# A change to a kernel

A Trainium2 kernel in Tile for eight cores. Each change is traced through the code before it is run; then its result is given, and at the end why.

## The inputs

From the reference program:

~~~python
kernel_name = 'mk_xattn_ffn_d2_seqx_r4_c03969'
~~~

The reference program's inputs, by name, type and shape, before any split over the cores:

~~~text
x: bfloat16 [64, 128, 256]
ctx_1024: bfloat16 [64, 128, 256]
L0_xattn_igate_w: bfloat16 [4, 768]
L0_xattn_igate_b: bfloat16 [4]
L0_xattn_fgate_w: bfloat16 [4, 768]
L0_xattn_fgate_b: bfloat16 [4]
L0_xattn_out_w: bfloat16 [256]
L0_ffn_weight: bfloat16 [256, 256]
L1_xattn_Wq: bfloat16 [256, 256]
L1_xattn_Wkv: bfloat16 [256, 512]
L1_ffn_w_gate: bfloat16 [1024, 256]
L1_ffn_w_up: bfloat16 [1024, 256]
L1_ffn_w_down: bfloat16 [256, 1024]
~~~

## The kernel

This version passes the check below.

~~~python
import numpy as np
from concourse import mybir
from concourse.libnrt import get_dma_mask_from_physical, logical_to_physical_core_id
A = mybir.AluOpType
F = mybir.ActivationFunctionType
X = mybir.AxisListType
ET = mybir.EngineType
BF = mybir.dt.bfloat16
F32 = mybir.dt.float32
F16 = mybir.dt.float16
NB = 8
S = 128
E = 256
NH = 4
DH = 64
INNER = 1024
LN_EPS = 1e-5
NEG = -1.0e30
R16 = 1536.0
R8 = 192.0
def input_shard_spec():
    shard = (("core_a", "core_b", "hbm"), None, None)
    rows = (("core_a", "core_b", "hbm"), None)
    return {"x": shard, "ctx_1024": shard, "L1_ffn_w_gate": rows, "L1_ffn_w_up": rows,
            "L1_ffn_w_down": (None, ("core_a", "core_b", "hbm"))}
def _phys(arm, rank):
    base = arm.logical - arm.logical % 8
    return logical_to_physical_core_id(base + rank, arm.node_id_4, trn_type="TRN2")
def _mask(arm, src, dst):
    return get_dma_mask_from_physical(_phys(arm, src), _phys(arm, dst))
def kernel(tc, ins, outs):
    nc = tc.nc
    V, AC, PL, PE, SP = nc.vector, nc.scalar, nc.gpsimd, nc.tensor, nc.sync
    with tc.sbuf_pool(name="sb", bufs=1) as sb, tc.psum_pool(name="ps", bufs=1) as pp:
        def T(name, shape, dt=BF):
            return sb.tile(shape, dt, name=name)
        def R(tag, shape, dt=BF, bufs=2):
            return sb.tile(shape, dt, name=tag, tag=tag, bufs=bufs)
        def mm2(name="mm2", dt=F32):
            return pp.tile([128, 2, 512], dt, name=name, tag="A", bufs=3)
        def tp(name="tp", dt=BF):
            return pp.tile([128, 4, 128], dt, name=name, tag="B", bufs=2)
        def sm(shape, name="sm", dt=F32):
            return pp.tile(shape, dt, name=name, tag="B", bufs=2)
        x = T("x", [128, NB, E])
        c = T("c", [128, NB, E])
        xr = ins["x"].rearrange("b s e -> s b e")
        cr = ins["ctx_1024"].rearrange("b s e -> s b e")
        AC.dma_start(out=c[:, 0:4], in_=cr[:, 0:4])
        SP.dma_start(out=x[:, 0:4], in_=xr[:, 0:4])
        AC.dma_start(out=c[:, 4:8], in_=cr[:, 4:8])
        SP.dma_start(out=x[:, 4:8], in_=xr[:, 4:8])
        AC.preload_act_table_set("natural_log_exp_and_others")
        gw = T("gw", [8, 3 * E])
        SP.dma_start(out=gw[0:4], in_=ins["L0_xattn_igate_w"][:, :])
        SP.dma_start(out=gw[4:8], in_=ins["L0_xattn_fgate_w"][:, :])
        gb = T("gb", [1, 2, NH])
        for j, nm in enumerate(("L0_xattn_igate_b", "L0_xattn_fgate_b")):
            SP.dma_start(out=gb[:, j], in_=ins[nm][:].rearrange("(o h) -> o h", o=1))
        wf = T("wf", [128, 2, E])
        SP.dma_start(out=wf[:], in_=ins["L0_ffn_weight"].rearrange("(k p) i -> p k i", p=128))
        wl = T("wl", [128, 3, 2, 128])
        SP.dma_start(out=wl[:, 0].rearrange("p k i -> p (k i)"), in_=ins["L1_ffn_w_gate"][:, :])
        SP.dma_start(out=wl[:, 1].rearrange("p k i -> p (k i)"), in_=ins["L1_ffn_w_up"][:, :])
        SP.dma_start(out=wl[:, 2], in_=ins["L1_ffn_w_down"].rearrange("(k p) i -> p k i", p=128))
        wq = T("wq", [128, 2, E])
        SP.dma_start(out=wq[:], in_=ins["L1_xattn_Wq"].rearrange("(k p) i -> p k i", p=128))
        wkv = T("wkv", [128, 2, 2 * E])
        SP.dma_start(out=wkv[:], in_=ins["L1_xattn_Wkv"].rearrange("(k p) i -> p k i", p=128))
        wo = T("wo", [128, E])
        SP.dma_start(out=wo[:], in_=ins["L0_xattn_out_w"][:].rearrange("(o e) -> o e", o=1).broadcast_to([128, E]))
        idb = T("idb", [128, 128])
        PL.memset(idb[:], 0.0)
        PL.affine_select(idb[:], idb[:], pattern=[[-1, 128]], compare_op=A.not_equal,
                         fill=1.0, base=0, channel_multiplier=1)
        id32 = T("id32", [128, 128], F32)
        V.tensor_copy(id32[:], idb[:])
        idh = T("idh", [128, 128], F16)
        V.tensor_copy(idh[:], idb[:])
        cm = T("cm", [128, 128])
        V.memset(cm[:], 0.0)
        PL.affine_select(cm[:], cm[:], pattern=[[1, 128]], compare_op=A.is_ge,
                         fill=NEG, base=0, channel_multiplier=-1)
        ind = T("ind", [128, 32])
        V.memset(ind[64:128], 0.0)
        V.tensor_copy(ind[0:32], idb[0:32, 0:32])
        V.tensor_copy(ind[32:64], idb[32:64, 32:64])
        indm = T("indm", [128, 32])
        V.tensor_scalar(indm[:], ind[:], -1.0, None, A.mult)
        cen = T("cen", [128, 128])
        V.memset(cen[:], 0.0)
        V.memset(cen[0:64, 0:64], -1.0 / DH)
        V.memset(cen[64:128, 64:128], -1.0 / DH)
        V.tensor_tensor(cen[:], cen[:], idb[:], A.add)
        ones32 = T("ones32", [128, 128], F32)
        PL.memset(ones32[:], 1.0)
        oneb = T("oneb", [128, 128])
        PL.memset(oneb[:], 1.0)
        va = T("va", [128, NB, NH, DH + 1])
        PL.memset(va[:, :, :, DH:DH + 1], 1.0)
        wfa = T("wfa", [128, 2, E])
        kTa = T("kTa", [128, 2, NB, S])
        vv = T("vv", [128, NB, E + 1])
        PL.memset(vv[:, :, E:E + 1], 1.0)
        def rsqrt(dst, src, scale, bias):
            AC.activation(dst, src, F.Ln, scale=scale, bias=bias)
            AC.activation(dst, dst, F.Exp, scale=-0.5)
        def transpose_in(src, ident):
            t = tp(dt=src.dtype)
            for k in range(2):
                for b in range(2):
                    PE.transpose(t[:, k * 2 + b], src[:, b, k * 128:(k + 1) * 128], ident[:])
            return t[:].rearrange("p (k b) s -> p k b s", k=2)
        def a_copy(dst, src):
            AC.activation(dst, src, F.Copy)
        q = T("q", [128, NB, E])
        qT = T("qT", [128, 2, NB, S])
        cT = T("cT", [128, 2, NB, S])
        e8 = T("e8", [128, 32], F32)
        asp = T("asp", [128, 128])
        PL.memset(asp[64:128], 0.0)
        msp = T("msp", [128, 128])
        PL.memset(msp[64:128], 0.0)
        wsc = T("wsc", [128, 4], F32)
        wiv = T("wiv", [128, 4], F32)
        asum = T("asum", [128, 4], F32)
        alls = T("alls", [128, 8, 4], F32)
        mine = T("mine", [128, 3 * E])
        allw = T("allw", [128, 8, 3 * E])
        w1 = T("w1", [128, E])
        x1 = T("x1", [128, NB, E])
        x2 = T("x2", [128, NB, E])
        x3 = T("x3", [128, NB, E], F32)
        xqT = T("xqT", [128, 2, NB, S])
        sgx = T("sgx", [128, NB], F32)
        sux = T("sux", [128, NB], F32)
        wqT = T("wqT", [128, 2, 2, 128])
        wkT = T("wkT", [128, 2, 2, 128])
        def prologue():
            mvs, rss = [], []
            for g in range(2):
                st = T(f"st{g}", [128, 4, 6], F32)
                mv = T(f"mv{g}", [128, 4, 2], F32)
                rs = T(f"rs{g}", [128, 4], F32)
                for i in range(4):
                    V.bn_stats(st[:, i], x[:, 4 * g + i])
                for i in range(4):
                    V.bn_aggr(mv[:, i], st[:, i])
                for h in range(2):
                    sl = slice(4 * g + 2 * h, 4 * g + 2 * h + 2)
                    a_copy(cT[:, :, sl], transpose_in(c[:, sl], idb))
                rsqrt(rs[:], mv[:, :, 1], 1.0, LN_EPS)
                mvs.append(mv)
                rss.append(rs)
            gt = sm([128, 6, 8], "gt", BF)
            for k in range(6):
                PE.transpose(gt[:, k], gw[:, k * 128:(k + 1) * 128], idb[0:8, 0:8])
            gts = T("gts", [128, 6, 8], F32)
            gwt = T("gwt", [128, 4, 8])
            a_copy(gts[:], gt[:])
            jk = T("jk", [128, 512])
            for j, f in enumerate((wf[:].rearrange("p a b -> p (a b)"),) + tuple(
                    wl[:, k].rearrange("p a b -> p (a b)") for k in range(3))):
                AC.activation(jk[:, 0:f.shape[1]], f, F.Abs, accum_out=asum[:, j:j + 1])
            gps_ = mm2("gps")
            gps = gps_[:, 0, 0:64].rearrange("p (j b h) -> p j b h", j=2, b=NB)
            for g in range(2):
                for i in range(4):
                    V.tensor_scalar(q[:, 4 * g + i], x[:, 4 * g + i], mvs[g][:, i, 0:1], rss[g][:, i:i + 1],
                                    A.subtract, A.mult)
            V.tensor_copy(gwt[:, 0:2], gts[:, 0:2])
            V.tensor_tensor(gwt[:, 2:4], gts[:, 2:4], gts[:, 4:6], A.add)
            for j in range(2):
                PE.matmul(gps[:, j], lhsT=oneb[0:1], rhs=gb[:, j].unsqueeze(1).broadcast_to([1, NB, NH]),
                          start=(j == 0), stop=False, skip_group_check=True)
            for pr in range(4):
                sl = slice(2 * pr, 2 * pr + 2)
                (V.tensor_copy if pr % 2 == 0 else a_copy)(qT[:, :, sl], transpose_in(q[:, sl], idb))
            for k in (2, 3, 0, 1):
                for b in range(NB):
                    src = cT[:, k - 2, b] if k >= 2 else qT[:, k, b]
                    PE.matmul(gps[:, :, b], lhsT=src, rhs=gwt[:, k].rearrange("p (j h) -> p j h", j=2),
                              start=False, stop=(b == NB - 1 and k == 1), skip_group_check=True)
            gsb = T("gsb", [128, 64], F32)
            V.tensor_copy(gsb[:], gps_[:, 0, 0:64])
            gp = mm2("gp")[0:64, 0, 0:128]
            PE.transpose(gp, gsb[:], id32[:])
            fab = T("fab", [32, 128], F32)
            AC.activation(fab[:], gp[32:64], F.Abs)
            AC.activation(fab[:], fab[:], F.Exp, scale=-1.0)
            AC.activation(fab[:], fab[:], F.Ln, bias=1.0)
            fmn = T("fmn", [32, 128], F32)
            V.tensor_scalar(fmn[:], gp[32:64], 0.0, None, A.min)
            V.tensor_copy(wqT[:], transpose_in(wq[:], idb))
            cs = T("cs", [32, 129], F32)
            V.memset(cs[:, 0:1], 0.0)
            V.tensor_tensor_scan(cs[:, 1:129], fmn[:], fab[:], 0.0, A.add, A.subtract)
            al = T("al", [32, 128], F32)
            V.tensor_tensor(al[:], gp[0:32], cs[:, 0:128], A.subtract)
            mx = T("mx", [32, 128], F32)
            V.tensor_tensor_scan(mx[:], al[:], al[:], -3.0e38, A.max, A.max)
            centred_values(0)
            V.tensor_copy(asp[0:32], al[:])
            V.tensor_copy(msp[0:32], mx[:])
            V.tensor_tensor(asp[32:64], al[:], asp[0:32], A.subtract)
            V.tensor_tensor(msp[32:64], mx[:], msp[0:32], A.subtract)
            en = T("en", [32, 128], F32)
            V.tensor_tensor(en[:], cs[:, 1:129], mx[:], A.add)
            V.tensor_scalar(en[:], en[:], -1.0, 25.0, A.mult, A.min)
            V.tensor_copy(wkT[:], transpose_in(wkv[:, :, 0:E], idb))
            AC.activation(en[:], en[:], F.Exp)
            return en
        def thresholds(en):
            ent = mm2("ent")[:, 0, 0:32]
            PE.transpose(ent, en[:], id32[0:32, 0:32])
            AC.activation(e8[:], ent, F.Copy, scale=8.0, bias=8.0e-8)
        def centred_values(h):
            vp = mm2("vc")
            vv4 = vp[:].rearrange("p i (b j d) -> p (i b) j d", b=2, j=2)
            for b in range(4):
                for j in range(2):
                    PE.matmul(vv4[:, b, j], lhsT=cT[:, j, 4 * h + b], rhs=cen[:], start=True, stop=True)
            a_copy(va[:, 4 * h:4 * h + 4, :, 0:DH], vp[:].rearrange("p i (b h d) -> p (i b) h d", b=2, h=NH))
        def ternary(f, j):
            V.tensor_scalar(f, f, wiv[:, j:j + 1], R8, A.mult, A.add)
            V.tensor_scalar(f, f, R8 + 1.0, R8 - 1.0, A.min, A.max)
        def linear0_weights():
            tot = sm([128, 1], "tot")
            PE.matmul(tot[:], lhsT=ones32[:], rhs=asum[:, 0:1], start=True, stop=True)
            V.tensor_scalar(wsc[:, 0:1], tot[:], 1.0 / (E * E), 1e-5, A.mult, A.max)
            V.reciprocal(wiv[:, 0:1], wsc[:, 0:1])
            ternary(wf[:].rearrange("p a b -> p (a b)"), 0)
            yield
            wfm = T("wfm", [128, 2], F32)
            V.tensor_reduce(wfm[:], wf[:], axis=X.X, op=A.add)
            V.tensor_scalar(wfm[:], wfm[:], 1.0 / E, None, A.mult)
            for k in range(2):
                V.tensor_scalar(wf[:, k], wf[:, k], wfm[:, k:k + 1], wsc[:, 0:1], A.subtract, A.mult)
            yield
            V.tensor_copy(wfa[:].rearrange("p k (a o) -> p k a o", a=2), transpose_in(wf[:], idb))
        def mlp_weights(cc):
            cc.wait_inc(cc.sems[0], 16, acquire=[alls[:]])
            tot = sm([128, 8, 4], "tot2")
            PE.matmul(tot[:].rearrange("p r j -> p (r j)"), lhsT=ones32[:],
                      rhs=alls[:].rearrange("p r j -> p (r j)"), start=True, stop=True)
            wts_ = T("wts_", [128, 3], F32)
            V.tensor_reduce(wts_[:], tot[:, :, 1:4].rearrange("p r j -> p j r"), axis=X.X, op=A.add)
            V.tensor_scalar(wsc[:, 1:4], wts_[:], 1.0 / (E * INNER), 1e-5, A.mult, A.max)
            V.reciprocal(wiv[:, 1:4], wsc[:, 1:4])
            yield
            for k in range(3):
                ternary(wl[:, k].rearrange("p a b -> p (a b)"), k + 1)
            yield
            for k in range(3):
                t = tp()
                for i in range(2):
                    PE.transpose(t[:, i], wl[:, k, i], idb[:])
                V.tensor_scalar(mine[:, k * E:(k + 1) * E], t[:, 0:2].rearrange("p a b -> p (a b)"), -R8, None, A.add)
            cc.remote_dma_broadcast_einops(allw[:], mine[:], remote_sem=cc.sems[1], repeat="R p f -> S p R f")
            cc.wait_inc(cc.sems[1], 16, acquire=[allw[:]])
        def keys_values():
            gq = mm2("gq")
            g32 = T("g32", [128, 2, E], F32)
            gsum = T("gsum", [128, 2], F32)
            gT = T("gT", [128, 2, E])
            for j in range(2):
                for k in range(2):
                    PE.matmul(gq[:, j, 0:E], lhsT=wkT[:, k, j], rhs=wqT[:, k].rearrange("p a b -> p (a b)"),
                              start=(k == 0), stop=(k == 1))
                AC.activation(g32[:, j], gq[:, j, 0:E], F.Copy, scale=1.0 / 16.0, accum_out=gsum[:, j:j + 1])
            yield
            V.tensor_scalar(gsum[:], gsum[:], -1.0 / E, None, A.mult)
            for j in range(2):
                V.tensor_scalar(gT[:, j], g32[:, j], gsum[:, j:j + 1], None, A.add)
            yield
            for h in range(2):
                vp = mm2("vp")
                vpv = vp[:].rearrange("p i (b e) -> p (i b) e", b=2)
                for i in range(4):
                    for j in range(2):
                        PE.matmul(vpv[:, i], lhsT=cT[:, j, 4 * h + i], rhs=wkv[:, j, E:2 * E],
                                  start=(j == 0), stop=(j == 1))
                a_copy(vv[:, 4 * h:4 * h + 4, 0:E], vpv)
                yield
            for i in range(2):
                kp = mm2("kp")
                for hf in range(2):
                    for j in range(2):
                        PE.matmul(kp[:, hf], lhsT=gT[:, j, i * 128:(i + 1) * 128],
                                  rhs=cT[:, j, 4 * hf:4 * hf + 4].rearrange("p b s -> p (b s)"),
                                  start=(j == 0), stop=(j == 1))
                a_copy(kTa[:, i], kp[:].rearrange("p a (b s) -> p (a b) s", b=4))
                yield
        def transposed(src, name):
            t = transpose_in(src, idb)
            xT = R(name, [128, 2, 2, S])
            a_copy(xT[:], t)
            sT = R(name + "q", [128, 2, 2, S])
            AC.activation(sT[:], t, F.Square)
            su = sm([128, 2, 2], "su")
            for i in range(2):
                for j, o in enumerate((xT, sT)):
                    for k in range(2):
                        PE.matmul(su[:, j, i:i + 1], lhsT=o[:, k, i], rhs=oneb[:, 0:1], start=(k == 0), stop=(k == 1))
            m = R(name + "m", [128, 2], F32)
            z = R(name + "z", [128, 2], F32)
            V.tensor_scalar(m[:], su[:, 0], 1.0 / E, None, A.mult)
            V.tensor_tensor(m[:], m[:], m[:], A.mult)
            V.scalar_tensor_tensor(z[:], su[:, 1], 1.0 / E, m[:], A.mult, A.subtract)
            V.tensor_scalar(z[:], z[:], 0.0, None, A.max)
            return xT, z
        def sequence_pair(pr):
            bs = (2 * pr, 2 * pr + 1)
            sl = slice(2 * pr, 2 * pr + 2)
            dd = mm2("dd")
            qk = mm2("qk")
            for r in range(2):
                for i, b in enumerate(bs):
                    for j in range(2):
                        PE.matmul(qk[:, r, i * 256 + j * 128:i * 256 + (j + 1) * 128],
                                  lhsT=cT[64 * r:64 * r + 64, j, b], rhs=qT[64 * r:64 * r + 64, j, b],
                                  start=True, stop=True)
            for r in range(2):
                for i, b in enumerate(bs):
                    o2 = dd[:, r, i * 256:(i + 1) * 256]
                    PE.matmul(o2.rearrange("p (j s) -> p j s", j=2), lhsT=idb[:], rhs=cm[:].unsqueeze(1).broadcast_to([128, 2, 128]),
                              start=(i == 0), stop=False, skip_group_check=True)
                    for j in range(2):
                        row = 4 * b + 2 * j + r
                        o1 = dd[:, r, i * 256 + j * 128:i * 256 + (j + 1) * 128]
                        PE.matmul(o1, lhsT=asp[:], rhs=ind[:, row:row + 1].broadcast_to([128, 128]), start=False, stop=False, skip_group_check=True)
                        PE.matmul(o1, lhsT=indm[:, row:row + 1].broadcast_to([128, 128]), rhs=msp[:], start=False, stop=(i == 1 and j == 1), skip_group_check=True)
            de = R("r_de", [128, 2, 512])
            cc_ = R("r_cc", [128, 2, 512])
            AC.activation(de[:], dd[:], F.Exp)
            V.tensor_tensor(cc_[:], qk[:], de[:], A.mult)
            yield
            hc = R("r_hc", [128, 2, NH, DH])
            sq = R("r_sq", [128, 2, NH, DH])
            sa = R("r_sa", [128, 2, NH], F32)
            for i, b in enumerate(bs):
                hv = sm([128, NH, DH + 1], "hp")
                for h in range(NH):
                    j, r = h // 2, h % 2
                    PE.matmul(hv[:, h], lhsT=cc_[:, r, i * 256 + j * 128:i * 256 + (j + 1) * 128],
                              rhs=va[:, b, h], start=True, stop=True)
                a_copy(hc[:, i], hv[:, :, 0:DH])
                AC.activation(sa[:, i], hv[:, :, DH], F.Abs)
            AC.activation(sq[:], hc[:], F.Square)
            yield
            ss = R("r_ss", [128, 8], F32)
            nn = R("r_nn", [128, 8], F32)
            V.scalar_tensor_tensor(nn[:], sa[:].rearrange("p b h -> p (b h)"), 8.0e-8, e8[:, 8 * pr:8 * pr + 8], A.add, A.max)
            V.scalar_tensor_tensor(nn[:], nn[:], LN_EPS * DH, nn[:], A.mult, A.mult)
            V.tensor_reduce(ss[:], sq[:].rearrange("p b h d -> p (b h) d"), axis=X.X, op=A.add)
            V.tensor_tensor(nn[:], ss[:], nn[:], A.add)
            yield
            hs = R("r_hs", [128, 2, NH], F32)
            rsqrt(hs[:].rearrange("p b h -> p (b h)"), nn[:], 1.0 / DH, 0.0)
            t1 = R("r_t1", [128, 2, E])
            V.tensor_tensor(t1[:].rearrange("p b (h d) -> p b h d", h=NH), hc[:],
                            hs[:].unsqueeze(3).broadcast_to([128, 2, NH, DH]), A.mult)
            PL.tensor_tensor(t1[:], t1[:], w1[:].unsqueeze(1).broadcast_to([128, 2, E]), A.mult)
            PL.tensor_tensor(x1[:, sl], t1[:], x[:, sl], A.add)
            yield
            yield
            xT, z = transposed(x1[:, sl], "r_x1T")
            yield
            r = R("r_r1", [128, 2], F32)
            rsqrt(r[:], z[:], 1.0, LN_EPS)
            fo = sm([128, 2, E], "fo")
            for i in range(2):
                for k in range(2):
                    PE.matmul(fo[:, i], lhsT=xT[:, k, i], rhs=wfa[:, k], start=(k == 0), stop=(k == 1))
            for i in range(2):
                V.scalar_tensor_tensor(x2[:, 2 * pr + i], fo[:, i], r[:, i:i + 1], x1[:, 2 * pr + i], A.mult, A.add)
            yield
            xT, z = transposed(x2[:, sl], "r_x2T")
            yield
            r = R("r_r2", [128, 2], F32)
            rsqrt(r[:], z[:], 1.0, LN_EPS)
            sc = sm([128, 2, S], "sc")
            for i in range(2):
                for k in range(2):
                    PE.matmul(sc[:, i], lhsT=xT[:, k, i], rhs=kTa[:, k, 2 * pr + i], start=(k == 0), stop=(k == 1))
            nm = R("r_nm", [128, 2], F32)
            V.tensor_reduce(nm[:], sc[:], axis=X.X, op=A.max, negate=True)
            V.tensor_tensor(nm[:], nm[:], r[:], A.mult)
            pe_ = R("r_pe", [128, 2, S])
            for i in range(2):
                AC.activation(pe_[:, i], sc[:, i], F.Exp, scale=r[:, i:i + 1], bias=nm[:, i:i + 1])
            yield
            pt = tp()
            for i in range(2):
                PE.transpose(pt[:, i], pe_[:, i], idb[:])
            pT = R("r_pT1", [128, 2, S])
            V.tensor_copy(pT[:], pt[:, 0:2])
            yield
            av = mm2("av")
            for i in range(2):
                PE.matmul(av[:, i, 0:E + 1], lhsT=pT[:, i], rhs=vv[:, 2 * pr + i], start=True, stop=True)
            rc = R("r_rc", [128, 2], F32)
            V.reciprocal(rc[:], av[:, :, E])
            sm3 = R("r_sm3", [128, 2], F32)
            for i in range(2):
                b = 2 * pr + i
                V.scalar_tensor_tensor(x3[:, b], av[:, i, 0:E], rc[:, i:i + 1], x2[:, b], A.mult, A.add,
                                       accum_out=sm3[:, i:i + 1])
            V.tensor_scalar(sm3[:], sm3[:], -1.0 / E, None, A.mult)
            xc = R("r_xc", [128, 2, E], F32)
            for i in range(2):
                PL.tensor_scalar(xc[:, i], x3[:, 2 * pr + i], sm3[:, i:i + 1], None, A.add)
            yield
            sq3 = R("r_sq3", [128, 2], F32)
            jk = R("r_jk3", [128, E])
            for i in range(2):
                AC.activation(jk[:], x3[:, 2 * pr + i], F.Square, bias=sm3[:, i:i + 1], accum_out=sq3[:, i:i + 1])
            r3 = R("r_r3", [128, 2], F32)
            rsqrt(r3[:], sq3[:], 1.0 / E, LN_EPS)
            yield
            am = R("r_am", [128, 2], F32)
            V.tensor_reduce(am[:], xc[:], axis=X.X, op=A.max, apply_absolute_value=True)
            V.tensor_tensor(am[:], am[:], r3[:], A.mult)
            V.tensor_scalar(am[:], am[:], 1e-5, 1.0 / 127.0, A.max, A.mult)
            qs = R("r_qs", [128, 2], F32)
            V.reciprocal(qs[:], am[:])
            V.tensor_tensor(qs[:], qs[:], r3[:], A.mult)
            xq = R("r_xq", [128, 2, E], F16)
            for i in range(2):
                PL.tensor_scalar(xq[:, i], xc[:, i], qs[:, i:i + 1], R16, A.mult, A.add)
            PL.tensor_scalar(sgx[:, sl], am[:], wsc[:, 1:2], None, A.mult)
            PL.tensor_scalar(sux[:, sl], am[:], wsc[:, 2:3], None, A.mult)
            yield
            AC.activation(xqT[:, :, sl], transpose_in(xq[:], idh), F.Copy, bias=-R16)
        ys = {}
        def mlp(b):
            gg = mm2("gg")
            uu = mm2("uu")
            for dst, w in ((gg, 0), (uu, E)):
                for n in range(2):
                    for k in range(2):
                        PE.matmul(dst[:, n].rearrange("p (r o) -> p r o", r=4), lhsT=xqT[:, k, b],
                                  rhs=allw[:, 4 * n:4 * n + 4, w + k * 128:w + (k + 1) * 128],
                                  start=(k == 0), stop=(k == 1))
            sg = R("r_sg", [128, INNER])
            AC.activation(sg[:], gg[:].rearrange("p a b -> p (a b)"), F.Silu, scale=sgx[:, b:b + 1])
            yield
            p = R("r_p", [128, INNER])
            m1 = R("r_m1", [128, 1], F32)
            V.tensor_tensor_reduce(p[:], sg[:], uu[:].rearrange("p a b -> p (a b)"), sux[:, b:b + 1], 1e-5,
                                   A.mult, A.max, accum_out=m1[:])
            jn = R("r_jn", [128, INNER])
            m2 = R("r_m2", [128, 1], F32)
            V.tensor_scalar(jn[:], p[:], -1.0, m1[:], A.mult, A.max, accum_out=m2[:])
            qs = R("r_qp", [128, 1], F32)
            V.tensor_scalar(m2[:], m2[:], 1.0 / 127.0, None, A.mult)
            V.reciprocal(qs[:], m2[:])
            yc = R("r_yc", [128, 1], F32, bufs=4)
            V.tensor_scalar(yc[:], m2[:], wsc[:, 3:4], None, A.mult)
            pq = R("r_pq", [128, INNER], F16)
            V.tensor_scalar(pq[:], p[:], qs[:], R16, A.mult, A.add)
            yield
            pT = R("r_pT", [128, 8, 128])
            for h in range(2):
                t = tp(dt=F16)
                for k in range(4):
                    PE.transpose(t[:, k], pq[:, (4 * h + k) * 128:(4 * h + k + 1) * 128], idh[:])
                AC.activation(pT[:, 4 * h:4 * h + 4], t[:], F.Copy, bias=-R16)
            yield
            yp = sm([128, E], "yp")
            for k in range(8):
                PE.matmul(yp[:], lhsT=pT[:, k], rhs=allw[:, k, 2 * E:3 * E], start=(k == 0), stop=(k == 7))
            y = T(f"y{b}", [128, E])
            V.scalar_tensor_tensor(y[:], yp[:], yc[:], x3[:, b], A.mult, A.add)
            ys[b] = y
        def drive(plan):
            t = 0
            live = list(plan)
            while live:
                for item in list(live):
                    if t >= item[0]:
                        try:
                            next(item[1])
                        except StopIteration:
                            live.remove(item)
                t += 1
        order = {ET.DVE, ET.Activation, ET.PE}
        with tc.manual_schedule(engines=order):
            en = prologue()
        if True:
            PL.tensor_scalar(w1[:], wo[:], 1.0, None, A.add)
            with tc.collective(replica_groups=[list(range(8))], shared_outs=[alls[:], allw[:]], sems=2) as cc:
                cc.remote_dma_broadcast_einops(alls[:], asum[:], remote_sem=cc.sems[0], repeat="R p f -> S p R f")
                def once(f, *a):
                    f(*a)
                    yield
                pairs = [(3 * p, sequence_pair(p)) for p in range(4)]
                drive(pairs
                      + [(0, once(centred_values, 1)), (0, once(thresholds, en)), (1, linear0_weights()),
                         (2, keys_values()), (4, mlp_weights(cc))])
            drive([(b, mlp(b)) for b in range(NB)][::-1])
        gat = T("gat", [128, 8, NB, E])
        ov = outs[0].rearrange("(c b) s e -> s c b e", c=8)
        with tc.collective(replica_groups=[list(range(8))], shared_outs=[gat[:]], sems=NB) as cc:
            for arm in tc.SwitchCoreId([ET.Pool, ET.SP], n=256):
                r = arm.logical % 8
                if r == 0:
                    cc.wait_entry_barrier(synchronizes=[gat[:]])
                    n = sum(bin(_mask(arm, i, 0)).count("1") for i in range(1, 8))
                    for b in range(NB):
                        cc.wait_inc(cc.sems[b], n, acquire=[gat[:, :, b]])
                        SP.dma_start(out=ov[:, 0, b], in_=ys[b][:])
                        SP.dma_start(out=ov[:, 1:8, b], in_=gat[:, 1:8, b])
                else:
                    for b in range(NB):
                        cc.remote_dma(gat[:, r, b], ys[b][:], remote_sem=cc.sems[b],
                                      pid=_phys(arm, 0) % 8, routing_id=arm.pa.rid,
                                      dma_engine_mask=_mask(arm, r, 0))
~~~

## The check

Each version is built for the chip and then run in the instruction-level simulator with its race detector on. The run must end, and the outputs must be finite and agree with the reference within bounds. A version can fail by a data race, a semaphore race, a deadlock, NaN or inf, wrong values, a read of memory that it has not written, or a refusal by the build. The simulator fills memory that was never written with NaN and refuses most reads of bytes that still belong to an earlier tile. Tile gives a tile its slot at its first write; tiles of one tag take their slots in the order in which the code first writes them, while other ready work may be reordered; a deadlock over slots is found when the kernel is built.

## Change 1, to the kernel above

~~~diff
--- before.py
+++ after.py
@@ -128,6 +128,9 @@
         mine = T("mine", [128, 3 * E])
         allw = T("allw", [128, 8, 3 * E])
         w1 = T("w1", [128, E])
+        mhalf = T("mhalf", [128, 2], F32)
+        PL.memset(mhalf[:], -0.5)
+        exps = []
         x1 = T("x1", [128, NB, E])
         x2 = T("x2", [128, NB, E])
         x3 = T("x3", [128, NB, E], F32)
@@ -295,20 +298,16 @@
             t = transpose_in(src, idb)
             xT = R(name, [128, 2, 2, S])
             a_copy(xT[:], t)
-            sT = R(name + "q", [128, 2, 2, S])
-            AC.activation(sT[:], t, F.Square)
-            su = sm([128, 2, 2], "su")
-            for i in range(2):
-                for j, o in enumerate((xT, sT)):
-                    for k in range(2):
-                        PE.matmul(su[:, j, i:i + 1], lhsT=o[:, k, i], rhs=oneb[:, 0:1], start=(k == 0), stop=(k == 1))
+            return xT
+        def rstd_of_sums(name, sums, sqs):
             m = R(name + "m", [128, 2], F32)
             z = R(name + "z", [128, 2], F32)
-            V.tensor_scalar(m[:], su[:, 0], 1.0 / E, None, A.mult)
-            V.tensor_tensor(m[:], m[:], m[:], A.mult)
-            V.scalar_tensor_tensor(z[:], su[:, 1], 1.0 / E, m[:], A.mult, A.subtract)
+            V.scalar_tensor_tensor(m[:], sums[:], 1.0 / (E * E), sums[:], A.mult, A.mult)
+            V.scalar_tensor_tensor(z[:], sqs[:], 1.0 / E, m[:], A.mult, A.subtract)
             V.tensor_scalar(z[:], z[:], 0.0, None, A.max)
-            return xT, z
+            r = R(name + "r", [128, 2], F32)
+            rsqrt(r[:], z[:], 1.0, LN_EPS)
+            return r
         def sequence_pair(pr):
             bs = (2 * pr, 2 * pr + 1)
             sl = slice(2 * pr, 2 * pr + 2)
@@ -347,6 +346,9 @@
                 a_copy(hc[:, i], hv[:, :, 0:DH])
                 AC.activation(sa[:, i], hv[:, :, DH], F.Abs)
             AC.activation(sq[:], hc[:], F.Square)
+            hw = R("r_hw", [128, 2, E])
+            PL.tensor_tensor(hw[:], hc[:].rearrange("p b h d -> p b (h d)"),
+                             w1[:].unsqueeze(1).broadcast_to([128, 2, E]), A.mult)
             yield
             ss = R("r_ss", [128, 8], F32)
             nn = R("r_nn", [128, 8], F32)
@@ -358,27 +360,37 @@
             hs = R("r_hs", [128, 2, NH], F32)
             rsqrt(hs[:].rearrange("p b h -> p (b h)"), nn[:], 1.0 / DH, 0.0)
             t1 = R("r_t1", [128, 2, E])
-            V.tensor_tensor(t1[:].rearrange("p b (h d) -> p b h d", h=NH), hc[:],
+            V.tensor_tensor(t1[:].rearrange("p b (h d) -> p b h d", h=NH),
+                            hw[:].rearrange("p b (h d) -> p b h d", h=NH),
                             hs[:].unsqueeze(3).broadcast_to([128, 2, NH, DH]), A.mult)
-            PL.tensor_tensor(t1[:], t1[:], w1[:].unsqueeze(1).broadcast_to([128, 2, E]), A.mult)
-            PL.tensor_tensor(x1[:, sl], t1[:], x[:, sl], A.add)
-            yield
-            yield
-            xT, z = transposed(x1[:, sl], "r_x1T")
-            yield
+            V.tensor_tensor(x1[:, sl], t1[:], x[:, sl], A.add)
+            yield
+            st = R("r_st1", [128, 2, 6], F32)
+            mv = R("r_mv1", [128, 2, 2], F32)
+            for i in range(2):
+                V.bn_stats(st[:, i], x1[:, 2 * pr + i])
+            for i in range(2):
+                V.bn_aggr(mv[:, i], st[:, i])
             r = R("r_r1", [128, 2], F32)
-            rsqrt(r[:], z[:], 1.0, LN_EPS)
+            rsqrt(r[:], mv[:, :, 1], 1.0, LN_EPS)
+            xT = transposed(x1[:, sl], "r_x1T")
+            yield
             fo = sm([128, 2, E], "fo")
             for i in range(2):
                 for k in range(2):
                     PE.matmul(fo[:, i], lhsT=xT[:, k, i], rhs=wfa[:, k], start=(k == 0), stop=(k == 1))
-            for i in range(2):
-                V.scalar_tensor_tensor(x2[:, 2 * pr + i], fo[:, i], r[:, i:i + 1], x1[:, 2 * pr + i], A.mult, A.add)
-            yield
-            xT, z = transposed(x2[:, sl], "r_x2T")
-            yield
-            r = R("r_r2", [128, 2], F32)
-            rsqrt(r[:], z[:], 1.0, LN_EPS)
+            s2 = R("r_s2", [128, 2], F32)
+            q2 = R("r_q2", [128, 2], F32)
+            for i in range(2):
+                V.scalar_tensor_tensor(x2[:, 2 * pr + i], fo[:, i], r[:, i:i + 1], x1[:, 2 * pr + i], A.mult, A.add,
+                                       accum_out=s2[:, i:i + 1])
+            yield
+            xT = transposed(x2[:, sl], "r_x2T")
+            for i in range(2):
+                jk = R("r_jk2", [128, E])
+                AC.activation(jk[:], x2[:, 2 * pr + i], F.Square, accum_out=q2[:, i:i + 1])
+            r = rstd_of_sums("r_n2", s2, q2)
+            yield
             sc = sm([128, 2, S], "sc")
             for i in range(2):
                 for k in range(2):
@@ -388,13 +400,14 @@
             V.tensor_tensor(nm[:], nm[:], r[:], A.mult)
             pe_ = R("r_pe", [128, 2, S])
             for i in range(2):
-                AC.activation(pe_[:, i], sc[:, i], F.Exp, scale=r[:, i:i + 1], bias=nm[:, i:i + 1])
+                last = AC.activation(pe_[:, i], sc[:, i], F.Exp, scale=r[:, i:i + 1], bias=nm[:, i:i + 1])
+            exps.append(last)
             yield
             pt = tp()
             for i in range(2):
                 PE.transpose(pt[:, i], pe_[:, i], idb[:])
             pT = R("r_pT1", [128, 2, S])
-            V.tensor_copy(pT[:], pt[:, 0:2])
+            a_copy(pT[:], pt[:, 0:2])
             yield
             av = mm2("av")
             for i in range(2):
@@ -408,15 +421,16 @@
                                        accum_out=sm3[:, i:i + 1])
             V.tensor_scalar(sm3[:], sm3[:], -1.0 / E, None, A.mult)
             xc = R("r_xc", [128, 2, E], F32)
-            for i in range(2):
-                PL.tensor_scalar(xc[:, i], x3[:, 2 * pr + i], sm3[:, i:i + 1], None, A.add)
+            PL.tensor_scalar(xc[:, 0], x3[:, 2 * pr], sm3[:, 0:1], None, A.add)
+            AC.activation(xc[:, 1], x3[:, 2 * pr + 1], F.Identity, bias=sm3[:, 1:2])
             yield
             sq3 = R("r_sq3", [128, 2], F32)
-            jk = R("r_jk3", [128, E])
-            for i in range(2):
+            for i in range(2):
+                jk = R("r_jk3", [128, E])
                 AC.activation(jk[:], x3[:, 2 * pr + i], F.Square, bias=sm3[:, i:i + 1], accum_out=sq3[:, i:i + 1])
             r3 = R("r_r3", [128, 2], F32)
-            rsqrt(r3[:], sq3[:], 1.0 / E, LN_EPS)
+            PL.tensor_scalar(r3[:], sq3[:], 1.0 / E, LN_EPS, A.mult, A.add)
+            PL.tensor_tensor(r3[:], r3[:], mhalf[:], A.pow)
             yield
             am = R("r_am", [128, 2], F32)
             V.tensor_reduce(am[:], xc[:], axis=X.X, op=A.max, apply_absolute_value=True)
@@ -443,7 +457,10 @@
                                   rhs=allw[:, 4 * n:4 * n + 4, w + k * 128:w + (k + 1) * 128],
                                   start=(k == 0), stop=(k == 1))
             sg = R("r_sg", [128, INNER])
-            AC.activation(sg[:], gg[:].rearrange("p a b -> p (a b)"), F.Silu, scale=sgx[:, b:b + 1])
+            act = AC.activation(sg[:], gg[:].rearrange("p a b -> p (a b)"), F.Silu, scale=sgx[:, b:b + 1])
+            for e in exps:
+                tc.add_manual_dep(act.ins, e.ins.name, mybir.DependencyInfo(
+                    mybir.DependencyClass.NoSync, mybir.DependencyReason.DATA), reason="one table switch")
             yield
             p = R("r_p", [128, INNER])
             m1 = R("r_m1", [128, 1], F32)
~~~

### Trace

1. Hunks in order.
 - Setup: adds the tile `mhalf` [128,2] F32, set by a GpSimd memset, and the Python list `exps`.
 - `transposed`: loses `sT`, `su` (PSUM tag B) and the variance chain, and returns only `xT`. A new `rstd_of_sums` uses tags `r_n2m`, `r_n2z`, `r_n2r`.
 - `sequence_pair`, second segment: adds `r_hw`, made on GpSimd from `hc` and `w1`.
 - Normalisation: `t1` now reads `hw`, the `x1` add moves to VectorE, and bn_stats/bn_aggr replace the PE sums. The yields around this part change.
 - Linear layer: `x2` gains `accum_out=s2`, and Square with accumulator `q2` gives the second rstd.
 - Softmax: the last Exp goes into `exps`, and the `pT` copy moves to ScalarE.
 - Tail: `xc[:, 1]` moves to ScalarE Identity, `jk` is allocated per i, and `r3` uses a GpSimd pow.
 - `mlp`: the Silu gets manual edges to the recorded Exps.

2. `mhalf`: `PL.memset(mhalf[:], -0.5)` is traced before any pair, and the only reader is `PL.tensor_tensor(r3[:], r3[:], mhalf[:], A.pow)`. Both are [128,2] F32 in SBUF, so GpSimd may access them. The base is a mean square plus 1e-5, which is positive, so the power is finite. The Trainium skill does not say whether GpSimd offers pow; nothing printed rejects it.

3. `rstd_of_sums`: m = sums·(1/E²)·sums is the squared mean, and z = sqs/E − m, clamped at 0. The operands are [128,2] F32, all starting at partition 0, so both SBUF inputs share a quadrant. `s2` is filled by both i columns before the yield, and `q2` by both Squares before the call. Every byte read has a writer.

4. `hw`: does `w1` exist yet? `PL.tensor_scalar(w1[:], wo[:], 1.0, None, A.add)` is traced before `drive(pairs ...)`. `hc[:, i]` is filled for i = 0 and 1 just above. Multiplying by w1 before hs instead of after gives the same product apart from bf16 rounding. This closes.

5. bn path: `st` [128,2,6] and `mv` [128,2,2] have the shapes that the prologue uses per block, with 256 elements per row. `mv[:, :, 1]` is [128,2], matching `r`. `x1[:, sl]` is written one segment earlier.

6. Has the removal of segments moved any read ahead of its writer? `drive` advances each generator by one segment per t, in list order, and `pairs` come first in the list. Count the new segments of pair 0, which starts at t=0:
 - t=0: dd, qk, cc_.
 - t=1: hv, hc, hw.
 - t=2: ss, nn.
 - t=3: hs, t1, x1.
 - t=4: bn and transposed(x1).
 - t=5: fo and x2.
 - t=6: transposed(x2), q2, r.
 - t=7: sc and Exp.
 - t=8: pt. t=9: av. t=10: sq3. t=11: am, sgx. t=12: xqT.
 
 In the old code the second bare `yield` made t=4 an empty segment, transposed(x1) ran at t=5 and sc at t=8. So sc moves one step earlier.

7. Producers against those times.
 - `thresholds` writes `e8` at t=0; it is read at t=2.
 - `centred_values(1)` runs at t=0, and pair 2 reads its half much later.
 - `linear0_weights` starts at t=1 and writes `wfa` in its third segment, t=3; fo reads it at t=5.
 - `mlp_weights` starts at t=4 and writes `wsc[:, 1:4]` in that segment; sgx reads it at t=11.
 - `vv` is read by av at t=9.
 
 Only `kTa` remains, read at t=7.

8. `keys_values` starts at t=2.
 - t=2: gq and g32, then `yield`.
 - t=3: gsum and gT, then `yield`.
 - t=4: vp h=0. t=5: vp h=1.
 - t=6: kp with i=0, `a_copy(kTa[:, i], ...)` writes `kTa[:, 0]`.
 - t=7: kp with i=1, which writes `kTa[:, 1]`.
 
 At t=7 the list holds the pairs ahead of (2, keys_values()). So pair 0 first traces `PE.matmul(sc[:, i], lhsT=xT[:, k, i], rhs=kTa[:, k, 2 * pr + i], ...)` for k = 0 and 1, reading kTa[:,0,0], kTa[:,1,0], kTa[:,0,1] and kTa[:,1,1]. The k=1 halves have no writer traced yet.

9. Could something else have filled `kTa[:, 1]`, or could the scheduler swap the two? `kTa = T("kTa", [128, 2, NB, S])` has no memset, unlike `vv` and `va`, and `a_copy(kTa[:, i], ...)` is its only writer. Dependencies come from trace order, so the later copy becomes a write after the read: sc runs before it on every schedule. In the old code sc stood at t=8, after both writes. Therefore pair 0 reads never-written bytes, whose simulator fill is NaN. Pair 1 reaches sc at 3+7=10, pairs 2 and 3 at 13 and 16, all after the write; only pair 0 is hit.

10. Remaining places. The tag-A and tag-B tiles of all pairs are first written before any `gg`, since the second `drive` follows the first. All four Exps are traced by then, so Silu depending on them makes no cycle if the edge means that `act` follows `e`. ScalarE is strict FIFO by the Trainium skill's ScalarE/VectorE queue rule, so recording only the second Exp of a pair suffices. With `r3` on GpSimd no later Exp follows in a pair.

11. The `pT` copy on ScalarE reads PSUM and writes SBUF, both legal. Identity with the bias `sm3[:, 1:2]` adds a per-partition constant, as the former tensor_scalar did. `jk` per i takes two slots of its tag, and each is only a dump for the accumulator.

12. Weighing: the certain fault is pair 0's score matmul at t=7 reading `kTa[:, 1, 0:2]` before `keys_values` writes it. It holds on every schedule. The doubts about pow and edge direction rest on unseen rules and rank below. The forecast is a read of memory never written; if the simulator reported only its consequence, that would be NaN in the scores.

Verdict before the run: it reads memory that it has not written, or goes out of bounds (chance of passing: 4 in 100).

### Result

The version read memory that it had not written, or went out of bounds.

~~~text
concourse.bass_interp.WorkerFailure: Worker process crashed during simulation: 1 (exit code 1), 2 (exit code 1), 4 (exit code 1), 5 (exit code 1), 6 (exit code 1), 7 (exit code 1), 8 (exit code 1)
Worker 1 raised RuntimeError: Attempt to read data for sbuf tensor kTa_157 (id: 26) accessed memory that's uninitialized
(The other workers' errors are in this exception's `raised`, and on stderr.)
~~~

## Trying a fix

Steps 8 and 9 found this fault: `kTa_157` in the message is the tile `kTa`, read at t=7 by pair 0's `sc` before `kTa[:, 1]` is written. `keys_values` must finish by t=6; starting it at t=1 supplies that and keeps the shortened pairs.

~~~diff
--- before.py
+++ after.py
@@ -515,5 +515,5 @@
                 drive(pairs
                       + [(0, once(centred_values, 1)), (0, once(thresholds, en)), (1, linear0_weights()),
-                         (2, keys_values()), (4, mlp_weights(cc))])
+                         (1, keys_values()), (4, mlp_weights(cc))])
             drive([(b, mlp(b)) for b in range(NB)][::-1])
         gat = T("gat", [128, 8, NB, E])
~~~

The `kTa` halves are now traced at t=5 and t=6, before `sc` at t=7. Their inputs `wkT`, `wqT`, `cT` and `wkv` are ready after the prologue. The tag-A tiles of `keys_values` are read out in their own segments, so the new slot order should not deadlock, and no tile is added. The remaining risk is a fault hidden behind the first, in the GpSimd power or the manual edges, and it is judged small. Chance of passing: 87 in 100.

The patched version passed the check.

The run confirms that starting `keys_values()` at t=1 cures the fault in the simulator (the patched version was not run on a chip). The patch undoes no line of the change; it only traces the work of `keys_values` one tick earlier against the pairs. One more `yield` before `sc`, or `keys_values()` listed ahead of `pairs`, would also order it. The pass proves no hunk alone.

## Why change 1 failed

Dependencies are recorded in trace order, as step 9 says, so a copy traced after a read can only be ordered behind it. At equal ticks the order of the list passed to `drive` decides, and `pairs` stand first. Before the change the second of two consecutive `yield` lines protected the score matmul: its empty segment kept the read one tick after the last copy.

A chip would be harmed (not run): the k=1 matmuls would take stale SBUF bytes as their half of the keys and give pair 0 wrong scores.

The trace in hindsight. The forecast was right, and by the real cause. Steps 6 to 9 decided it, and their counts hold: the segment count of pair 0, the ticks of `keys_values`, and the finding that only pair 0 is affected.

Step 10's use of the FIFO rule is incomplete. The queue keeps the order in which the scheduler emits the two Exps of a pair, and the rule alone does not say that this is trace order; their order touches only the table switch, not the result.

Step 2 left GpSimd `A.pow` open and step 10 made the edge direction conditional. Both lines stand unchanged in the patched version, which passed, so they build and do not deadlock there. Each Silu's input comes, through `av`, `x3` and `xqT`, from the Exps of its own pair, so an enforced edge that put those Exps behind it would close a cycle; the pass therefore speaks for `act` following `e`.

To carry over. When a change adds, removes or moves a `yield` in a generator of a hand-driven interleave, or changes a start tick or the order of the list, recount the tick of every read of a tile that another generator fills, including list order within the same tick.
